# A change to a kernel

A Trainium2 kernel in raw Bass. Each change is traced through the code before it is run; then its result is given, and at the end why.

## The inputs

From the reference program:

~~~python
kernel_name = 'mk_seq_preln_d1_jaxref_r8_f1b352'
~~~

The reference program's inputs, by name, type and shape:

~~~text
L0_attn_x: float32 [8, 512, 128]
L0_attn_g: float32 [1]
L0_attn_uv_w: float32 [640, 128]
L0_attn_gamma: float32 [2, 128]
L0_attn_beta: float32 [2, 128]
L0_attn_w_rel: float32 [255]
L0_attn_o_w: float32 [128, 256]
L0_attn_res_scale: float32 [128]
L0_ffn_gamma: float32 [128]
L0_ffn_beta: float32 [128]
L0_ffn_Wr: float32 [128, 8]
L0_ffn_br: float32 [8]
L0_ffn_W1: float32 [8, 128, 512]
L0_ffn_b1: float32 [8, 512]
L0_ffn_W2: float32 [8, 512, 128]
L0_ffn_b2: float32 [8, 128]
~~~

## The kernel

This version passes the check below. Parts that the changes do not touch are left out, as marked.

~~~python
import concourse.bass as bass
from concourse import mybir
from contextlib import ExitStack
BATCH, L, D, S, E = 8, 512, 128, 128, 256
NE, F, TOPK = 8, 512, 2
P = 128
T = L // P
NT = BATCH * T
ROWS = BATCH * L
REGION = ROWS + P
SLOTS = NE * REGION + P
NSLOT = 16
FIRST, OLD = 5, 6
NA = FIRST * L * TOPK // P - (NE - 1)
NB1 = (OLD * L * TOPK - NA * P + NE * (P - 1)) // P
NB2 = ((OLD + 1) * L * TOPK - NA * P + NE * (P - 1)) // P
LV = 3
NBLK = ROWS * TOPK // P + NE - 1
NB = NBLK - NA
RW = D + 2
NOWHERE = ROWS * TOPK + 808
EPS = 1e-5
POOL_A, POOL0, ROPE, SOFT, TOP, POS = 9, 22, 4, 10, 3, 6
SEG_AT = 8
TABA, TAIL_AT, TABB = 16, 2, 22
HALF = S // 2
PARTS = ((0, 0), (0, 1), (1, 0))
MID_AT, XN_AT, ROUTER_AT, EXP_AT, PREFIX_AT, COUNT_AT = 2, 3, 5, 7, 8, 10
SCATTER_AT, TAILS_AT, ADD_AT, RES_AT = 11, 29, 61, 4
WROW = F + D + T
def build_layer(nc, x, g, uv_w, gamma, beta, w_rel, o_w, res_scale, ffn_gamma, ffn_beta,
                Wr, br, W1, b1, W2, b2, rope_cos, rope_sin, out):
    f32, f32r, u32, i32 = mybir.dt.float32, mybir.dt.float32r, mybir.dt.uint32, mybir.dt.int32
    ALU = mybir.AluOpType
    ACT = mybir.ActivationFunctionType
    AX = mybir.AxisListType.X
    slots = nc.dram_tensor("slots", [SLOTS, RW], f32).ap()
    y2 = nc.dram_tensor("y2", [ROWS * TOPK, D], f32).ap()
    w_long = nc.dram_tensor("w_long", [1, 3 * P], f32).ap()
    NREL = w_rel.shape[1]
    ctx = ExitStack()
    with ctx:
        def sb(name, shape, dt=f32):
            return ctx.enter_context(nc.sbuf_tensor(name, shape, dt))
        def sem(name):
            return ctx.enter_context(nc.semaphore(name))
        def ps(name, shape):
            return ctx.enter_context(nc.psum_tensor(name, shape, f32))
        B_xT, B_m = ps("B_xT", [P, 512]), ps("B_m", [P, 512])
        B_uv, B_S, B_o = ps("B_uv", [P, 1024]), ps("B_S", [P, 2, 512]), ps("B_o", [P, 1024])
        B_T = (B_xT[:, 0:P], B_S[:, 0, 0:P])
        B_h = (B_uv[:, 0:F], B_uv[:, F:2 * F])
        B_y = (B_o[:, 0:D], B_o[:, 512:512 + D])
        ident = sb("ident", [P, P])
        flip = sb("flip", [P, P])
        ones = sb("ones", [P, P])
        before = sb("before", [P, P])
# ... lines 58 to 70 left out
        G = sb("G", [P, 2, 2 * P], f32r)
# ... lines 72 to 74 left out
        g_col = sb("g_col", [P, 1])
        cosT = sb("cosT", [P, L])
        sinT = sb("sinT", [P, L])
        res_rep = sb("res_rep", [P, D])
# ... lines 79 to 82 left out
        W1s = sb("W1s", [P, NE, WROW])
        W2s = sb("W2s", [P, NE * F])
        b1_rows = sb("b1_rows", [NE * T, P])
        b1_min = sb("b1_min", [P, NE * T])
        c_rows = sb("c_rows", [2 * NE + 1, D])
# ... lines 88 to 109 left out
        base2 = sb("base2", [P, L])
        gbase = sb("gbase", [P, 2, L])
        t1 = sb("t1", [P, 2, L])
        w_row = th_u[0:1, 0:3 * P]
        t2 = sb("t2", [P, 2, L])
# ... lines 115 to 117 left out
        K = sb("K", [P, T, L])
# ... lines 119 to 156 left out
        seg_off = sb("seg_off", [P, LV * NE + 1])
        seg_step = sb("seg_step", [P, LV * NE])
        tail_pos = sb("tail_pos", [P, NE], i32)
        ge_a = th_u[:, 0:NA * NE].rearrange("p (n e) -> p n e", n=NA)
        gen_a = th_v[:, 0:NA * NE].rearrange("p (n e) -> p n e", n=NA)
        ge_b = th_u[:, 0:NB * LV * NE].rearrange("p (n e) -> p n e", n=NB)
        gen_b = th_v[:, 0:NB * LV * NE].rearrange("p (n e) -> p n e", n=NB)
        blk_e = sb("blk_e", [P, max(NA, NB)])
        blk_s = sb("blk_s", [P, max(NA, NB)])
        blk_r = sb("blk_r", [P, max(NA, NB)])
        row_tab = sb("row_tab", [P, NBLK], i32)
        w_tab = sb("w_tab", [P, NBLK], i32)
        d_tab = sb("d_tab", [P, NBLK], i32)
        xb = sb("xb", [P, NSLOT, RW])
        xbT = sb("xbT", [P, 2, P])
        hT = K[:, 0:2, :]
        W1c = [b[:, :, :].rearrange("p k l -> p (k l)")[:, 0:WROW] for b in (t1, t2, qk, s_rel)]
        yd = sb("yd", [P, 2, D])
        yb = u2[:, :, :].rearrange("p q l -> p (q l)").rearrange("p (n d) -> p n d", n=NSLOT)
        fin = [x_all[:, b * T * TOPK:(b + 1) * T * TOPK, :].rearrange("p (t k) d -> p t k d", k=TOPK) for b in range(4)]
        fin += [w.rearrange("p k l -> p (k l)").rearrange("p (t k d) -> p t k d", t=T, k=TOPK)
                for w in (gbase[:, :, :], th_v[:, :].rearrange("p (k l) -> p k l", k=2))]
        fin += [v2[:, q, :, :].rearrange("p t (k d) -> p t k d", k=TOPK) for q in range(2)]
        s_dve0, s_act0 = sem("setup_dve_step"), sem("table_loaded")
        s_ld_uvw, s_ld_b1, s_ld_small, s_ld_skew = sem("uvw_loaded"), sem("b1_loaded"), sem("small_loaded"), sem("skew_loaded")
        s_w_row, s_ld_rope, s_ld_rep, s_ld_w1 = sem("bias_row_filled"), sem("rope_loaded"), sem("rep_loaded"), sem("w1_loaded")
        s_ld_w2, s_ld_b2 = sem("w2_loaded"), sem("b2_loaded")
        s_ld_g, s_ld_affine, s_ld_last = sem("g_loaded"), sem("ffn_affine_loaded"), sem("last_bias_loaded")
        s_pool0 = sem("pool_constants")
        s_wT_ps, s_wT = sem("weights_transposed_psum"), sem("weights_transposed")
        s_b1_ps, s_b1 = sem("b1T_ps"), sem("b1T_step")
        s_c_ps, s_c_rows, s_d_ps, s_d = sem("c_rows_ps"), sem("c_rows_ready"), sem("d_ps"), sem("d_ready")
        x_loaded = sem("x_loaded")
        ln1_step, ln1_var, ln1_rstd = sem("ln1_step"), sem("ln1_var"), sem("ln1_rstd")
        mr1_ready, rg_ready, xs_ready, z_ready, res_step = sem("mr1_ready"), sem("rg_ready"), sem("xs_ready"), sem("z_ready"), sem("res_step")
        xT_ps, xT_ready, xT_split = sem("xT_ps"), sem("xT_ready"), sem("xT_split")
        proj_ps, silu_done = sem("proj_ps"), sem("silu_done")
        scaled, rope_step = sem("base_scaled"), sem("rope_step")
        s_ps, k_step = sem("scores_ps"), sem("k_step")
        av_ps, gated, ow_ps, x1_ready = sem("av_ps"), sem("gated"), sem("ow_ps"), sem("x1_ready")
        ln2_step, ln2_var, ln2_rstd = sem("ln2_step"), sem("ln2_var"), sem("ln2_rstd")
        sc2_ready, xs2_ready, acc_ready = sem("sc2_ready"), sem("xs2_ready"), sem("acc_ready")
        xn_copied = (sem("xn_copied_even"), sem("xn_copied_odd"))
        xnT_ps, xnT_ready, logit_ps = sem("xnT_ps"), sem("xnT_ready"), sem("logit_ps")
        soft_step, exp_done = sem("softmax_step"), sem("exp_done")
        top_step, prefix_ps, pos_step = sem("top_step"), sem("prefix_ps"), sem("pos_step")
        scattered = (sem("scattered_even"), sem("scattered_odd"))
        cnt_ps, tabA_step, tabB_step = sem("count_ps"), sem("tableA_step"), sem("tableB_step")
        seg_known = sem("segments_step")
        dump_zeroed, tails = sem("dump_zeroed"), sem("tails_zeroed")
        blk_loaded = [sem(f"blk_loaded{n}") for n in range(NSLOT)]
        blk_stored = [sem(f"blk_stored{n}") for n in range(NSLOT)]
        xbT_ps, xbT_ready = sem("xbT_ps"), sem("xbT_ready")
# ... lines 210 to 219 left out
        def after(eng, s, value):
            if not isinstance(value, int) or value > 0:
                eng.wait_ge(s, value)
        def tok(b):
            return bass.ds(b * T, T)
        def apart(eng):
            eng.sem_inc(takes_wait[eng.engine], 1)
        def pipeline(eng):
            def at(t):
                return [b if 0 <= b < BATCH else None for b in (t + 2, t + 1, t, t - 1)] + [t]
            for t in range(1, BATCH):
                yield at(t)
        def loads_of(n):
            return 16 * (n // NSLOT + 1)
        def puts_below(k, end):
            return 16 * len(range(k, end, NSLOT))
        def y2_rows(b):
            return y2[b * L * TOPK:(b + 1) * L * TOPK, :].rearrange("(t p k) d -> p t (k d)", p=P, k=TOPK)
        def out_rows(b):
            return out[b, :, :].rearrange("(t p) d -> p t d", p=P)
        def zero_tails(eng, experts):
            for e in experts:
                row = eng.value_load(tail_pos[0:1, e:e + 1], min_val=0, max_val=SLOTS - 2 * P)
                eng.dma_start(slots[bass.ds(row, P), :], zrow[:, :]).then_inc(tails, 16)
        @block.sync
        def _(sp):
            def load_x(b):
                if b > 0:
                    sp.wait_ge(x_loaded, 16 * b)
                sp.dma_start(x_all[:, b * T:(b + 1) * T, :],
                             x[b, :, :].rearrange("(t p) d -> p t d", p=P)).then_inc(x_loaded, 16)
            load_x(0)
            sp.dma_start(uvw_raw[:, :, :], uv_w.rearrange("(c p) d -> p c d", p=P)).then_inc(s_ld_uvw, 16)
            with nc.allow_non_contiguous_dma(reason="128 words each, once"):
                sp.dma_start(g_col[:, :], g.partition_broadcast(P)).then_inc(s_ld_g, 16)
                sp.dma_start(b1_rows[:, :], b1.rearrange("e (c p) -> (e c) p", p=P)).then_inc(s_ld_b1, 16)
                load_x(1)
                sp.dma_start(cosT[:, :], rope_cos).then_inc(s_ld_rope, 16)
                for lo, hi in ((0, HALF), (HALF, 0)):
                    sp.dma_start(sinT[lo:lo + HALF, :], rope_sin[hi:hi + HALF, :]).then_inc(s_ld_rope, 16)
                sp.dma_start(W2s[:, :].rearrange("p (e c d) -> p e c d", e=NE, c=T),
                             W2.rearrange("e (c p) d -> p e c d", p=P)).then_inc(s_ld_w2, 16)
                for rep, vector in ((res_rep, res_scale), (br_rep, br)):
                    sp.dma_start(rep[:, :], vector.partition_broadcast(P)).then_inc(s_ld_rep, 16)
                load_x(2)
                sp.dma_start(wr_sb[:, :], Wr).then_inc(s_ld_affine, 16)
                sp.dma_start(fg_col[:, :], ffn_gamma.rearrange("(d a) -> d a", a=1)).then_inc(s_ld_affine, 16)
                sp.dma_start(fb_col[:, :], ffn_beta.rearrange("(d a) -> d a", a=1)).then_inc(s_ld_affine, 16)
            sp.dma_start(c_rows[NE + 1:2 * NE + 1, :], b2).then_inc(s_ld_b2, 16)
            sp.dma_start(W1s[:, :, 0:F],
                         W1.rearrange("e h f -> h e f")).then_inc(s_ld_w1, 16)
            for b in range(3, BATCH):
                load_x(b)
            sp.wait_ge(s_pool0, POOL0)
            sp.dma_start(slots[NE * REGION:SLOTS, :], zrow[:, :]).then_inc(dump_zeroed, 16)
            def copy_rows(b):
                sp.wait_ge(xs2_ready, b + 1)
                after(sp, scattered[b % 2], 16 * TOPK * T * (b // 2))
                sp.dma_start(rows[:, b % 2, 1, :, 0:D], rows[:, b % 2, 0, :, 0:D]).then_inc(xn_copied[b % 2], 16)
            for b in range(BATCH - 1):
                copy_rows(b)
            def load_block(n):
                k = n % NSLOT
                row = sp.value_load(row_tab[0:1, n:n + 1], min_val=0, max_val=SLOTS - P)
                sp.dma_start(xb[:, k, :], slots[bass.ds(row, P), :]).then_inc(blk_loaded[k], 16)
            sp.wait_ge(tabA_step, TABA)
            sp.wait_ge(scattered[0], 16 * TOPK * T * ((FIRST + 1) // 2))
            sp.wait_ge(scattered[1], 16 * TOPK * T * (FIRST // 2))
# ... lines 288 to 316 left out
            def last_load(eng, t):
                eng.dma_start(fin[BATCH - 1][:, t].rearrange("p k d -> p (k d)"),
                              y2_rows(BATCH - 1)[:, t, :]).then_inc(late_loaded[t], 16)
            def last_store(eng, t):
                eng.wait_ge(late_step, 2 * t + 2)
                eng.dma_start(out_rows(BATCH - 1)[:, t, :], acc[:, (BATCH - 1) * T + t, :]).then_inc(stored, 16)
# ... lines 323 to 332 left out
        def _(pool):
            pool.memset(ones[:, :], 1.0).then_inc(s_pool0, 1)
            pool.memset(ident[:, :], 0.0).then_inc(s_pool0, 1)
            pool.memset(eye8[:, :, :], 0.0).then_inc(s_pool0, 1)
            pool.memset(flip[:, :], 0.0).then_inc(s_pool0, 1)
            pool.memset(minus_half[:, :], -0.5).then_inc(s_pool0, 1)
            pool.wait_ge(s_pool0, 5)
            pool.affine_select(out=ident[:, :], in_=ident[:, :], compare_op=ALU.not_equal, fill=1.0,
                               base=0, pattern=[[-1, P]], channel_multiplier=1).then_inc(s_pool0, 1)
            pool.affine_select(out=before[:, :], in_=ones[:, :], compare_op=ALU.is_gt, fill=0.0,
# ... lines 343 to 347 left out
            def later_constants():
                pool.memset(upto[:, :, :], 1.0).then_inc(s_pool0, 1)
                pool.memset(zrow[:, :], 0.0).then_inc(s_pool0, 1)
                pool.memset(own[:, :, :], 0.0).then_inc(s_pool0, 1)
                pool.memset(taken[:, 0:1], 0.0).then_inc(s_pool0, 1)
                pool.iota(iota8[:, :], [[1, NE]], 0, 0, allow_small_or_imprecise_dtypes=True).then_inc(s_pool0, 1)
                pool.iota(region8[:, :], [[REGION, NE]], 0, 0, allow_small_or_imprecise_dtypes=True).then_inc(s_pool0, 1)
                pool.iota(blk_id[:, :], [[1, NBLK]], 0, 0, allow_small_or_imprecise_dtypes=True).then_inc(s_pool0, 1)
                pool.iota(blk128[:, :], [[P, NBLK]], 0, 0, allow_small_or_imprecise_dtypes=True).then_inc(s_pool0, 1)
                pool.iota(dest[:, :, :], [[1, TOPK], [TOPK * P, T]], 0, TOPK,
                          allow_small_or_imprecise_dtypes=True).then_inc(s_pool0, 1)
                pool.wait_ge(s_pool0, POOL_A + 9)
                pool.affine_select(out=upto[:, :, :], in_=upto[:, :, :], compare_op=ALU.is_ge, fill=0.0,
                                   base=0, pattern=[[1, LV * NE], [-1, LV * NE]], channel_multiplier=0).then_inc(s_pool0, 1)
                pool.affine_select(out=own[:, :, :], in_=own[:, :, :], compare_op=ALU.not_equal, fill=1.0,
                                   base=0, pattern=[[-1, NE], [0, P]], channel_multiplier=1).then_inc(s_pool0, 1)
                pool.wait_ge(s_pool0, POOL_A + 11)
                pool.affine_select(out=own[:, :, :], in_=own[:, :, :], compare_op=ALU.is_gt, fill=1.0,
                                   base=NE, pattern=[[0, NE], [0, P]], channel_multiplier=-1).then_inc(s_pool0, 1)
                pool.memset(zrow[:, D:D + 1].bitcast(u32), NOWHERE).then_inc(s_pool0, 1)
                pool.wait_ge(s_pool0, POOL0)
            def ln1_pow(b):
                pool.wait_ge(ln1_var, b + 1)
                after(pool, z_ready, b)
                pool.tensor_tensor(rs1[:, :, :], pw1[:, :, :],
                                   minus_half[:, :].rearrange("p (a t) -> p a t", a=2),
                                   ALU.pow).then_inc(ln1_rstd, 1)
            def residual(b, q):
                pool.wait_ge(z_ready, b + 1)
                pool.tensor_tensor(z[:, q % 2], z[:, q % 2], res_rep[:, :].unsqueeze(1).broadcast_to([P, T, D]),
                                   ALU.mult).then_inc(res_step, 1)
                pool.wait_ge(res_step, 2 * b + 1)
                after(pool, x1_ready, b)
                pool.tensor_tensor(res[:, :, :], z[:, q % 2], x_all[:, tok(b), :], ALU.add).then_inc(res_step, 1)
            def ln2_pow(b):
                pool.wait_ge(ln2_var, b + 1)
                pool.tensor_tensor(rs2[:, :, :], pw2[:, :, :],
                                   minus_half[:, :].rearrange("p (a t) -> p a t", a=2),
                                   ALU.pow).then_inc(ln2_rstd, 1)
            def scatter_tile(b, q, c):
                if c == 0:
                    pool.wait_ge(pos_step, POS * (b + 1))
                    pool.wait_ge(soft_step, SOFT * (b + 1))
                    pool.wait_ge(xn_copied[b % 2], 16 * (b // 2 + 1))
                pool.indirect_dma_start(
                    out=slots, out_offset=bass.IndirectOffsetOnAxis(ap=pos[:, q % 2, c:c + 1], axis=0),
                    in_=rows[:, q % 2, c // T, c % T, :], in_offset=None).then_inc(scattered[b % 2], 16)
            def scatter(b, q):
                for c in range(TOPK * T):
                    scatter_tile(b, q, c)
            ln1_pow(0)
            later_constants()
            ln1_pow(1)
            pool.wait_ge(s_ld_rep, 16 * 2)
            ln1_pow(2)
            residual(0, 0)
            for n, p, a, r, q in pipeline(pool):
                if a is not None and n is not None:
                    residual(a, q)
                if r is not None:
                    ln2_pow(r)
                if n is not None:
                    ln1_pow(n)
                if r is not None and r > 0 and n is not None:
                    scatter(r - 1, q)
                if a == BATCH - 2:
                    residual(a, q)
                    scatter(r - 1, q)
                if a == BATCH - 1:
                    scatter(r - 1, q)
            ln2_pow(BATCH - 1)
            scatter(BATCH - 2, BATCH - 2)
            def put(n):
                k = n % NSLOT
                pool.wait_ge(y_ready, n + 1)
                pool.indirect_dma_start(
                    out=y2, out_offset=bass.IndirectOffsetOnAxis(ap=xb[:, k, D:D + 1].bitcast(u32), axis=0),
                    in_=yb[:, k, :], in_offset=None, bounds_check=ROWS * TOPK - 1,
                    oob_is_err=False).then_inc(blk_stored[k], 16)
# ... lines 427 to 431 left out
        def _(act):
# ... lines 433 to 442 left out
            act.wait_ge(s_ld_skew, 32)
            act.dma_start(w_skew[:, :], bass.AP(tensor=w_long.tensor, offset=0,
                                                ap=[[1, P], [1, 2 * P]])).then_inc(s_ld_skew, 16)
            def evac_xT(b, q):
                act.wait_ge(xT_ps, b + 1)
                after(act, proj_ps, 3 * b - 3)
                nc.scalar.activation(xT[:, q % 2, 0, :], B_xT[:, :], ACT.Copy).then_inc(xT_ready, 1)
            def silu(b, n, q):
                act.wait_ge(proj_ps, 3 * b + n + 1)
                if n == 0:
                    after(act, scaled, 2 * b)
                if n == 1:
                    after(act, gated, b - 1)
# ... lines 456 to 460 left out
            def evac_xnT(b):
                act.wait_ge(xnT_ps, b + 1)
                after(act, logit_ps, b)
                after(act, s_ld_affine, 0 if b else 48)
                nc.scalar.activation(xnT[:, :], B_m[:, :], ACT.Identity, bias=fb_col[:, :],
                                     scale=fg_col[:, :]).then_inc(xnT_ready, 1)
            def exps(b):
                act.wait_ge(soft_step, SOFT * b + 3)
                nc.scalar.activation(th[:, :, :], lm[:, :, :], ACT.Tanh, scale=0.5).then_inc(exp_done, 1)
            def tile_affine(outs, ins, scale, bias, each=None):
                for t in range(T):
                    last = nc.scalar.activation(outs(t), ins(t), ACT.Identity, bias=bias[:, t:t + 1],
                                                scale=scale[:, t:t + 1])
                    if each is not None and t < T - 1:
                        last.then_inc(each, 1)
                return last
            def scaled_x(b):
                act.wait_ge(rg_ready, 2 * b + 2)
                after(act, xT_ps, b)
                apart(act)
                tile_affine(lambda t: xs[:, t, :], lambda t: x_all[:, bass.ds(b * T + t, 1), :].rearrange("p a d -> p (a d)"),
                            rg, mrg, xs_ready).then_inc(xs_ready, 1)
            def first_norm(b, q):
                act.wait_ge(mr1_ready, b + 1)
                after(act, res_step, 2 * b - 2)
                apart(act)
                tile_affine(lambda t: z[:, q % 2, t, :], lambda t: x_all[:, bass.ds(b * T + t, 1), :].rearrange("p a d -> p (a d)"),
                            rs1[:, 0, :], mr1).then_inc(z_ready, 1)
            def squares(b, j):
                act.wait_ge(s_ps, 4 * b + j + 1)
                after(act, k_step, 8 * b + 2 * j - 2)
                after(act, s_ld_last, 0 if b else 16)
                nc.scalar.activation(s_rel[:, j % 2, :], B_S[:, j % 2, :], ACT.Relu, bias=w_last[:, :]).then_inc(k_step, 1)
                if j == 0:
                    after(act, av_ps, b)
                act.wait_ge(k_step, 8 * b + 2 * j + 1)
                nc.scalar.activation(K[:, j, :], s_rel[:, j % 2, :], ACT.Square).then_inc(k_step, 1)
            def scale_base(b):
                after(act, s_ld_small, 0 if b else 32)
                act.wait_ge(silu_done, 3 * b + 1)
                after(act, rope_step, ROPE * b - 1)
                for k in range(2):
                    nc.scalar.activation(gbase[:, k, :], base2[:, :], ACT.Identity, bias=gb[:, 1, k:k + 1],
                                         scale=gb[:, 0, k:k + 1]).then_inc(scaled, 1)
            def residual_of_ffn(i):
                act.wait_ge(sc2_ready, i // T + 1)
                act.wait_ge(xs2_ready, i // T + 1)
                nc.scalar.activation(acc[:, i, :], acc[:, i, :], ACT.Identity, bias=mr2[:, i:i + 1],
                                     scale=sc2[:, i:i + 1]).then_inc(acc_ready, 1)
            def evac_d(h):
                act.wait_ge(s_d_ps, h + 1)
                nc.scalar.activation(d_b1[:, 4 * h:4 * h + 4, 0:D], B_m[:, :].rearrange("p (e d) -> p e d", d=D),
                                     ACT.Copy).then_inc(s_d, 1)
            def weights_of(n):
# ... lines 515 to 523 left out
            def block_input(n):
                act.wait_ge(xbT_ps, n + 1)
                after(act, h_ps, n - 1)
                nc.scalar.activation(xbT[:, n % 2, :], B_T[n % 2], ACT.Identity, bias=fb_col[:, :],
                                     scale=fg_col[:, :]).then_inc(xbT_ready, 1)
            def weighted(n):
                act.wait_ge(yd_ready, n + 1)
                nc.scalar.activation(yb[:, n % NSLOT, :], yd[:, n % 2, :], ACT.Copy,
                                     scale=xb[:, n % NSLOT, D + 1:D + 2]).then_inc(y_ready, 1)
# ... lines 533 to 578 left out
                if n is not None:
                    silu(n, 0, q)
            for n in range(NBLK + 2):
                if n + 2 < NBLK:
                    weights_of(n + 2)
                if n >= 2:
                    weighted(n - 2)
                if n + 2 < NBLK:
                    block_input(n + 2)
                if n == XN_AT:
                    evac_xnT(BATCH - 1)
                if n % 2 == 0 and RES_AT <= n < RES_AT + 2 * NT:
                    residual_of_ffn((n - RES_AT) // 2)
                if n == EXP_AT:
                    exps(BATCH - 1)
            for k in range(NSLOT):
                act.wait_ge(blk_stored[k], puts_below(k, NBLK))
            for t in (1, 3):
                act.dma_start(fin[BATCH - 1][:, t].rearrange("p k d -> p (k d)"),
                              y2_rows(BATCH - 1)[:, t, :]).then_inc(late_loaded[t], 16)
            for t in (1, 3):
                act.wait_ge(late_step, 2 * t + 2)
                act.dma_start(out_rows(BATCH - 1)[:, t, :], acc[:, (BATCH - 1) * T + t, :]).then_inc(stored, 16)
        @block.tensor
        def _(te):
            te.wait_ge(s_pool0, POOL_A)
            te.wait_ge(s_ld_uvw, 32)
            for c in range(4):
                last = nc.tensor.transpose(B_uv[:, c * P:(c + 1) * P], uvw_raw[:, c, :], ident[:, :])
            nc.tensor.transpose(B_uv[:, 4 * P:5 * P], uvw_raw[:, 4, :], ident[:, :])
            for c in range(2):
                last = nc.tensor.transpose(B_uv[:, 640 + c * P:768 + c * P], ow_raw[:, c * P:(c + 1) * P], ident[:, :])
            last.then_inc(s_wT_ps, 1)
            te.wait_ge(s_ld_b1, 16)
            nc.tensor.transpose(B_m[:, 0:NE * T], b1_rows[:, :], ident[0:NE * T, 0:NE * T]).then_inc(s_b1_ps, 1)
            def bias_window():
                te.wait_ge(s_ld_skew, 48)
                for s in range(2):
                    d = 1 - s
                    last = nc.tensor.matmul(B_o[:, s * P:(s + 1) * P], w_skew[:, d * P:(d + 1) * P], flip[:, :],
                                            start=True, stop=True)
                last.then_inc(s_wT_ps, 1)
            def constant_rows(experts):
                if 0 in experts:
                    te.wait_ge(s_b1, 4)
                    te.wait_ge(s_ld_w2, 16)
                for e in experts:
                    for c in range(T):
                        i = e * T + c
                        last = nc.tensor.matmul(B_m[0:NE + 1, P:2 * P], b1_cols[:, i, :], W2s[:, i * D:(i + 1) * D],
                                                start=(i == 0), stop=(i == NE * T - 1))
                if NE - 1 in experts:
                    last.then_inc(s_c_ps, 1)
            def constants_of(h):
                if h == 0:
                    te.wait_ge(s_c_rows, 1)
                    te.wait_ge(s_pool0, POOL0)
                    te.wait_ge(s_ld_b2, 16)
                after(te, s_d, h)
                for i in range(4):
                    last = nc.tensor.matmul(B_m[:, i * D:(i + 1) * D], own[:, 4 * h + i, :], c_rows[:, :],
                                            start=True, stop=True)
                last.then_inc(s_d_ps, 1)
            def transpose_x(b):
                after(te, silu_done, 3 * b - 2)
                for t in range(T):
                    te.wait_ge(xs_ready, T * b + t + 1)
                    last = nc.tensor.transpose(B_xT[:, t * P:(t + 1) * P], xs[:, t, :], ident[:, :])
                last.then_inc(xT_ps, 1)
            def project_base(b, q):
                te.wait_ge(xT_split, b + 1)
                for k, (w_part, x_part) in enumerate(PARTS):
                    last = nc.tensor.matmul(B_xT[:, :], uvT[:, w_part, 4 * P:5 * P], xT[:, q % 2, x_part, :],
                                            start=(k == 0), stop=(k == len(PARTS) - 1))
                last.then_inc(proj_ps, 1)
            def project_u(b, q):
                after(te, silu_done, 3 * b)
                for c in range(2):
                    for k, (w_part, x_part) in enumerate(PARTS):
                        last = nc.tensor.matmul(B_uv[:, c * 512:(c + 1) * 512], uvT[:, w_part, c * P:(c + 1) * P],
                                                xT[:, q % 2, x_part, :], start=(k == 0), stop=(k == len(PARTS) - 1))
                last.then_inc(proj_ps, 1)
            def project_v(b, q):
                te.wait_ge(silu_done, 3 * b + 2)
                for t in range(T):
                    for k, (x_part, w_part) in enumerate(PARTS):
                        last = nc.tensor.matmul(B_uv[:, t * E:(t + 1) * E], xT[:, q % 2, x_part, t * P:(t + 1) * P],
                                                uvT[:, w_part, E:2 * E], start=(k == 0), stop=(k == len(PARTS) - 1))
                last.then_inc(proj_ps, 1)
            def scores(b):
                te.wait_ge(rope_step, ROPE * (b + 1))
                for j in range(T):
                    if not isinstance(b, int) or 4 * b + j >= 2:
                        te.wait_ge(k_step, 8 * b + 2 * j - 3)
                    varies = (2 - j) * P
                    last = nc.tensor.matmul(B_S[:, j % 2, :], qk[:, 1, j * P:(j + 1) * P], qk[:, 0, :],
                                            start=True, stop=True)
                    if varies > 0:
                        for part in range(2):
                            last = nc.tensor.matmul(B_S[:, j % 2, L - varies:], ident_r[:, :], G[:, part, 0:varies],
                                                    start=False, stop=(part == 1), skip_group_check=True)
                    last.then_inc(s_ps, 1)
            def attend(b, q, tiles):
                if 0 in tiles:
                    te.wait_ge(silu_done, 3 * b + 3)
                    after(te, x1_ready, b)
                for j in tiles:
                    te.wait_ge(k_step, 8 * b + 2 * j + 2)
                    for c in range(2):
                        last = nc.tensor.matmul(B_o[:, c * 512:(c + 1) * 512], v2[:, q % 2, j, c * P:(c + 1) * P],
                                                K[:, j, :], start=(j == 0), stop=(j == T - 1))
                if T - 1 in tiles:
                    last.then_inc(av_ps, 1)
            def output(b):
                te.wait_ge(gated, b + 1)
                for t in range(T):
                    for c in range(2):
                        last = nc.tensor.matmul(B_o[:, t * P:(t + 1) * P], go[:, c, t * P:(t + 1) * P], owT[:, c, :],
                                                start=(c == 0), stop=(c == 1))
                last.then_inc(ow_ps, 1)
            def transpose_xn(b, q):
                after(te, pos_step, POS * (b - 1) + 1)
                if b == 0:
                    te.wait_ge(s_d, 2)
                te.wait_ge(xs2_ready, b + 1)
                for t in range(T):
                    last = nc.tensor.transpose(B_m[:, t * P:(t + 1) * P], rows[:, q % 2, 0, t, 0:D], ident[:, :])
                last.then_inc(xnT_ps, 1)
            def router(b):
                te.wait_ge(xnT_ready, b + 1)
                for t in range(T):
                    last = nc.tensor.matmul(B_m[:, t * NE:(t + 1) * NE], xnT[:, t * P:(t + 1) * P], wr_sb[:, :],
                                            start=True, stop=True)
                last.then_inc(logit_ps, 1)
            def prefix(b):
                te.wait_ge(top_step, TOP * (b + 1))
                nc.tensor.matmul(B_m[:, 0:T * NE], before_r[:, :], sel[:, :, :], start=True, stop=False)
                for t in range(T - 1):
                    nc.tensor.matmul(B_m[:, (t + 1) * NE:T * NE], ones_r[:, :],
                                     sel[:, t, :].unsqueeze(1).broadcast_to([P, T - 1 - t, NE]),
                                     start=False, stop=False, skip_group_check=True)
                last = nc.tensor.matmul(B_m[:, 0:T * NE], ones_r[:, :], selcum[:, :].unsqueeze(1).broadcast_to([P, T, NE]),
                                        start=False, stop=True)
                last.then_inc(prefix_ps, 1)
            def count(i, batches):
                te.wait_ge(pos_step, POS * batches)
                nc.tensor.matmul(B_m[:, 0:NE], ones_r[:, :], selcum[:, :], start=True, stop=True).then_inc(cnt_ps, 1)
            def block_rows(n):
                te.wait_ge(blk_loaded[n % NSLOT], loads_of(n))
                after(te, xbT_ready, n - 1)
                if n == 0:
                    te.wait_ge(silu_done, 3 * BATCH)
                if n == 1:
                    te.wait_ge(k_step, 8 * BATCH - 3)
                nc.tensor.transpose(B_T[n % 2], xb[:, n % NSLOT, 0:D], ident[:, :]).then_inc(xbT_ps, 1)
            def hidden(n):
                te.wait_ge(W1c_ready, n + 1)
                te.wait_ge(xbT_ready, n + 1)
                after(te, h_ready, n - 1)
                for c in range(T):
                    last = nc.tensor.matmul(B_h[n % 2][:, c * P:(c + 1) * P], W1c[n % 4][:, c * P:(c + 1) * P],
                                            xbT[:, n % 2, :], start=True, stop=True)
                last.then_inc(h_ps, 1)
            def expert_out(n):
                w = te.value_load(w_tab[0:1, n:n + 1], min_val=0, max_val=(NE - 1) * F)
                te.wait_ge(h_ready, n + 1)
                after(te, yd_ready, n - 1)
                if n == 0:
                    te.wait_ge(x1_ready, BATCH)
                for c in range(T):
                    last = nc.tensor.matmul(B_y[n % 2], hT[:, n % 2, c * P:(c + 1) * P],
                                            W2s[:, bass.ds(w + c * D, D)], start=(c == 0), stop=(c == T - 1))
                last.then_inc(y_ps, 1)
            transpose_x(0)
            bias_window()
            te.wait_ge(s_wT, 2)
            project_base(0, 0)
            project_u(0, 0)
            constant_rows((0, 1))
            project_v(0, 0)
            constant_rows((2,))
            te.wait_ge(s_wT, 4)
            scores(0)
            transpose_x(1)
            constant_rows((3, 4))
            project_base(1, 1)
            project_u(1, 1)
            constant_rows((5, 6, 7))
            attend(0, 0, (0, 1))
            constants_of(0)
            transpose_x(2)
            attend(0, 0, (2,))
            constants_of(1)
            attend(0, 0, (3,))
            project_v(1, 1)
            project_base(2, 2)
            output(0)
            for n, p, a, r, q in pipeline(te):
                if a == BATCH - 2:
                    count(0, FIRST)
                if a == BATCH - 1:
                    count(1, OLD)
                scores(a)
                if p is not None:
                    project_u(p, q + 1)
                attend(a, q, (0, 1))
                if a == BATCH - 2:
# ... lines 786 to 827 left out
        def _(dve):
            def chain(s, total, b):
                count = [0]
                def link(ins, wait=True):
                    count[0] += 1
                    assert count[0] <= total
                    ins.then_inc(s, 1)
                    if wait:
                        dve.wait_ge(s, total * b + count[0])
                return link
            tt, ts, stt = nc.vector.tensor_tensor, nc.vector.tensor_scalar, nc.vector.scalar_tensor_tensor
            cp, red = nc.vector.tensor_copy, nc.vector.tensor_reduce
            def scan_constants():
                dve.wait_ge(s_pool0, POOL_A)
                cp(ones_r[:, :], ones[:, :])
                cp(before_r[:, :], before[:, :])
                ts(selcum[:, :], ones[:, 0:NE], 0.0, None, ALU.mult).then_inc(s_dve0, 1)
            def bias_row():
                dve.wait_ge(s_ld_skew, 16)
                cp(w_row[:, NREL:], w_row[:, NREL - 1:NREL].broadcast_to([1, 3 * P - NREL])).then_inc(s_w_row, 1)
            def weights_high():
                dve.wait_ge(s_wT_ps, 1)
                cp(uvT[:, 0, :], B_uv[:, 0:640]).then_inc(s_wT, 1)
            def weights_low():
                dve.wait_ge(s_wT, 1)
                tt(uvT[:, 1, :], B_uv[:, 0:640], uvT[:, 0, :].bitcast(f32), ALU.subtract)
                cp(owT[:, :, :], B_uv[:, 640:896].rearrange("p (c d) -> p c d", c=2)).then_inc(s_wT, 1)
            def expert_bias():
                dve.wait_ge(s_b1_ps, 1)
                ts(d_b1[:, :, D:D + T], B_m[:, 0:NE * T].rearrange("p (e c) -> p e c", e=NE), -1.0, None,
                   ALU.mult).then_inc(s_b1, 1)
                ts(b1_min[:, :], B_m[:, 0:NE * T], 0.0, None, ALU.min).then_inc(s_b1, 1)
                ts(b1_cols[:, :, NE:NE + 1].rearrange("p i m -> p (i m)"), B_m[:, 0:NE * T], 0.0, None,
                   ALU.max).then_inc(s_b1, 1)
                dve.wait_ge(s_b1, 2)
                ecm = [P, NE, T, NE]
                tt(b1_cols[:, :, 0:NE].rearrange("p (e c) m -> p e c m", c=T),
                   b1_min[:, :].rearrange("p (e c) -> p e c", c=T).unsqueeze(3).broadcast_to(ecm),
                   eye8[:, :, :].unsqueeze(2).broadcast_to(ecm), ALU.mult).then_inc(s_b1, 1)
            def bias_window():
                dve.wait_ge(s_wT_ps, 2)
                cp(ident_r[:, :], ident[:, :])
                dve.wait_ge(s_ld_last, 16)
                ts(G[:, 0, :], B_o[:, 0:2 * P], w_last[:, :], None, ALU.subtract).then_inc(s_wT, 1)
                dve.wait_ge(s_wT, 3)
                stt(G[:, 1, :], B_o[:, 0:2 * P], w_last[:, :], G[:, 0, :].bitcast(f32), ALU.subtract,
                    ALU.subtract).then_inc(s_wT, 1)
            def ln1_stats(b):
                link = chain(ln1_step, 3, b)
                dve.wait_ge(x_loaded, 16 * b + 16)
                for t in range(T):
                    last = nc.vector.bn_stats(st1[:, t, :], x_all[:, bass.ds(b * T + t, 1), :].rearrange("p a d -> p (a d)"))
                link(last)
                apart(dve)
                for t in range(T):
                    last = nc.vector.bn_aggr(mv1[:, t, :], st1[:, t, :])
                link(last)
                ts(pw1[:, 0, :], mv1[:, :, 1], EPS, None, ALU.add)
                link(ts(c1[:, :], mv1[:, :, 1], EPS * EPS, EPS ** 3, ALU.mult, ALU.add))
                tt(pw1[:, 1, :], mv1[:, :, 1], c1[:, :], ALU.max).then_inc(ln1_var, 1)
            def ln1_apply(b):
                dve.wait_ge(ln1_rstd, b + 1)
                after(dve, z_ready, b)
                stt(mr1[:, :], mv1[:, :, 0], -1.0, rs1[:, 0, :], ALU.mult, ALU.mult).then_inc(mr1_ready, 1)
                after(dve, xs_ready, T * b)
                ts(rg[:, :], rs1[:, 1, :], g_col[:, :], None, ALU.mult).then_inc(rg_ready, 1)
                dve.wait_ge(rg_ready, 2 * b + 1)
                stt(mrg[:, :], mv1[:, :, 0], -1.0, rg[:, :], ALU.mult, ALU.mult).then_inc(rg_ready, 1)
            def xT_rest(b, q):
                dve.wait_ge(xT_ready, b + 1)
                tt(xT[:, q % 2, 1, :], B_xT[:, :], xT[:, q % 2, 0, :].bitcast(f32), ALU.subtract).then_inc(xT_split, 1)
            both = [P, 2, L]
            def rope_cos(b):
                dve.wait_ge(s_ld_rope, 48)
                dve.wait_ge(scaled, 2 * b + 2)
                after(dve, rope_step, ROPE * b)
                tt(t1[:, :, :], gbase[:, :, :], cosT[:, :].unsqueeze(1).broadcast_to(both),
                   ALU.mult).then_inc(rope_step, 1)
            def rope_sin(b):
                after(dve, rope_step, ROPE * b)
                dve.wait_ge(scaled, 2 * b + 2)
                for lo, hi in ((0, HALF), (HALF, 0)):
                    tt(t2[lo:lo + HALF, :, :], gbase[hi:hi + HALF, :, :],
                       sinT[hi:hi + HALF, :].unsqueeze(1).broadcast_to([HALF, 2, L]), ALU.mult).then_inc(rope_step, 1)
            def rope_sum(b):
                dve.wait_ge(rope_step, ROPE * b + 3)
                after(dve, s_ps, 4 * b)
                tt(qk[:, :, :], t1[:, :, :], t2[:, :, :], ALU.add).then_inc(rope_step, 1)
            def gate(b, q):
                dve.wait_ge(av_ps, b + 1)
                after(dve, ow_ps, b)
                tt(go[:, :, :], B_o[:, :].rearrange("p (c l) -> p c l", c=2),
                   u2[:, q % 2, :].rearrange("p (c l) -> p c l", c=2), ALU.mult).then_inc(gated, 1)
            def ln2_stats(b):
                link = chain(ln2_step, 2, b)
                dve.wait_ge(ow_ps, b + 1)
                dve.wait_ge(res_step, 2 * b + 2)
                x1 = acc[:, tok(b), :]
                stt(x1, B_o[:, 0:T * D].rearrange("p (t d) -> p t d", t=T), 1.0 / S, res[:, :, :],
                    ALU.mult, ALU.add).then_inc(x1_ready, 1)
# ... lines 928 to 937 left out
            def ln2_apply(b, q):
                dve.wait_ge(ln2_rstd, b + 1)
                ts(sc2[:, tok(b)], rs2[:, 0, :], 1.0, None, ALU.add)
                stt(mr2[:, tok(b)], mv2[:, :, 0], -1.0, rs2[:, 0, :], ALU.mult, ALU.mult).then_inc(sc2_ready, 1)
                after(dve, scattered[b % 2], 16 * TOPK * T * (b // 2))
                for t in range(T):
                    last = ts(rows[:, q % 2, 0, t, 0:D], acc[:, b * T + t, :], mv2[:, t, 0:1], rs2[:, 1, t:t + 1],
                              ALU.subtract, ALU.mult)
                last.then_inc(xs2_ready, 1)
            def logits(b):
                link = chain(soft_step, SOFT, b)
                dve.wait_ge(logit_ps, b + 1)
                link(tt(lg[:, :, 0:NE], B_m[:, 0:T * NE].rearrange("p (t e) -> p t e", t=T),
                        br_rep[:, :].unsqueeze(1).broadcast_to([P, T, NE]), ALU.add))
                for t in range(T):
# ... lines 953 to 958 left out
                link(last)
                return link
            def softmax(b, q, link):
                dve.wait_ge(exp_done, b + 1)
                link(ts(em[:, :, :], th[:, :, :], -1.0, 1.0, ALU.mult, ALU.add))
                link(nc.vector.reciprocal(em[:, :, :], em[:, :, :]))
                link(stt(ex[:, :, :], th[:, :, :], 1.0, em[:, :, :], ALU.add, ALU.mult))
                link(red(sm[:, :], ex[:, :, 0:NE], AX, ALU.add))
                link(nc.vector.reciprocal(ri[:, :], sm[:, :]))
                link(tt(rows[:, q % 2, :, :, D + 1:D + 2].rearrange("p k t a -> p t (k a)"), ex[:, :, NE:NE + TOPK],
                        ri[:, :].unsqueeze(2).broadcast_to([P, T, TOPK]), ALU.mult), wait=False)
            def top(b):
                link = chain(top_step, TOP, b)
                ktne = [P, TOPK, T, NE]
                link(cp(idf[:, :, :], i8[:, :, 0:TOPK].rearrange("p t k -> p k t")))
                link(tt(pick[:, :, :, :], iota8[:, :].unsqueeze(1).unsqueeze(1).broadcast_to(ktne),
                        idf[:, :, :].unsqueeze(3).broadcast_to(ktne), ALU.is_equal))
                link(tt(sel[:, :, :], pick[:, 0, :, :], pick[:, 1, :, :], ALU.add), wait=False)
            def positions(b, q):
                link = chain(pos_step, POS, b)
                dve.wait_ge(prefix_ps, b + 1)
                link(tt(pe[:, :, :], B_m[:, 0:T * NE].rearrange("p (t e) -> p t e", t=T),
                        region8[:, :].unsqueeze(1).broadcast_to([P, T, NE]), ALU.add))
                link(red(ssum[:, :], sel[:, :, :].bitcast(f32).rearrange("p t e -> p e t"), AX, ALU.add))
# ... lines 983 to 990 left out
            def table_a():
                count = [0]
                def tab(ins):
                    count[0] += 1
                    ins.then_inc(tabA_step, 1)
                    dve.wait_ge(tabA_step, count[0])
                    return count[0]
                pne = [P, NA, NE]
                dve.wait_ge(cnt_ps, 1)
                tab(cp(cnt[:, :], B_m[:, 0:NE]))
                yield
                tab(cp(cnt_i[:, 0, :], cnt[:, :]))
# ... lines 1003 to 1019 left out
            def segments():
                count = [0]
                def link(ins):
                    count[0] += 1
                    ins.then_inc(seg_known, 1)
                    dve.wait_ge(seg_known, count[0])
                dve.wait_ge(cnt_ps, 2)
                link(cp(cnt[:, :], B_m[:, 0:NE]))
                yield
                link(ts(cnt_i[:, 1, :], cnt[:, :], float(P - 1), None, ALU.add))
# ... lines 1030 to 1035 left out
                dve.wait_ge(cnt_ps, 3)
                link(cp(cnt[:, :], B_m[:, 0:NE]))
                assert count[0] == SEG_AT
                yield
# ... lines 1040 to 1045 left out
            def last_residual(q):
                dve.wait_ge(z_ready, BATCH)
                tt(z[:, q % 2], z[:, q % 2], res_rep[:, :].unsqueeze(1).broadcast_to([P, T, D]),
                   ALU.mult).then_inc(res_step, 1)
                dve.wait_ge(res_step, 2 * BATCH - 1)
                tt(res[:, :, :], z[:, q % 2], x_all[:, tok(BATCH - 1), :], ALU.add).then_inc(res_step, 1)
            def table_b():
                count = [0]
                def tab(ins):
                    count[0] += 1
                    ins.then_inc(tabB_step, 1)
                    dve.wait_ge(tabB_step, count[0])
                    return count[0]
                pns = [P, NB, LV * NE]
                dve.wait_ge(cnt_ps, 4)
                tab(cp(cnt[:, :], B_m[:, 0:NE]))
                assert tab(tt(tail_pos[:, :], cnt[:, :], region8[:, :], ALU.add)) == TAIL_AT
                tab(ts(cnt_i[:, 0, :], cnt[:, :], float(P - 1), None, ALU.add))
# ... lines 1064 to 1087 left out
                tab(ts(w_tab[:, NA:], blk_s[:, 0:NB], float(NE - 1), float(F), ALU.min, ALU.mult))
                assert tab(ts(d_tab[:, NA:], blk_s[:, 0:NB], float(NE - 1), float(WROW), ALU.min, ALU.mult)) == TABB
                yield
            def hidden_relu(n):
                dve.wait_ge(h_ps, n + 1)
                after(dve, y_ps, n - 1)
                if n == 0:
                    dve.wait_ge(av_ps, BATCH)
                tt(hT[:, n % 2, :].rearrange("p (c r) -> p c r", c=T), B_h[n % 2].rearrange("p (c r) -> p c r", c=T),
                   W1c[n % 4][:, F + D:F + D + T].unsqueeze(2).broadcast_to([P, T, P]), ALU.max).then_inc(h_ready, 1)
            def expert_sum(n):
                dve.wait_ge(y_ps, n + 1)
                after(dve, y_ready, n - 1)
                tt(yd[:, n % 2, :], B_y[n % 2], W1c[n % 4][:, F:F + D], ALU.add).then_inc(yd_ready, 1)
            def add_choice(i):
                b, k = i // TOPK, i % TOPK
                a = acc[:, b * T:(b + 1) * T, :]
                if k == 0:
                    dve.wait_ge(acc_ready, T * (b + 1))
                    dve.wait_ge(fin_loaded[b], 16)
                else:
                    dve.wait_ge(fin_step, i)
                tt(a, a, fin[b][:, :, k, :], ALU.add).then_inc(fin_step, 1)
            bias_row()
            ln1_stats(0)
            scan_constants()
            weights_high()
            dve.wait_ge(s_ld_g, 16)
            ln1_apply(0)
            weights_low()
            expert_bias()
            xT_rest(0, 0)
            bias_window()
            ln1_stats(1)
            rope_cos(0)
            rope_sin(0)
            ln1_apply(1)
            rope_sum(0)
            ln1_stats(2)
            xT_rest(1, 1)
            ln1_apply(2)
            rope_cos(1)
            dve.wait_ge(s_c_ps, 1)
            cp(c_rows[0:NE + 1, :], B_m[0:NE + 1, P:2 * P]).then_inc(s_c_rows, 1)
            rope_sin(1)
            rope_sum(1)
            xT_rest(2, 2)
            gate(0, 0)
            ln2_stats(0)
            dve.wait_ge(s_dve0, 1)
            dve.wait_ge(s_pool0, POOL0)
            dve.wait_ge(s_ld_rep, 16 * 2)
            first_table, rest = table_a(), segments()
            for n, p, a, r, q in pipeline(dve):
                if n is not None:
                    ln1_stats(n)
                if a == BATCH - 2:
# ... lines 1145 to 1208 left out
_INS = ["L0_attn_x", "L0_attn_g", "L0_attn_uv_w", "L0_attn_gamma", "L0_attn_beta", "L0_attn_w_rel",
        "L0_attn_o_w", "L0_attn_res_scale", "L0_ffn_gamma", "L0_ffn_beta", "L0_ffn_Wr", "L0_ffn_br",
        "L0_ffn_W1", "L0_ffn_b1", "L0_ffn_W2", "L0_ffn_b2"]
def rope_tables():
    import numpy as np
    inv_freq = np.float32(10000.0) ** (np.arange(HALF, dtype=np.float32) / np.float32(HALF))
    angle = (np.arange(L, dtype=np.float32)[None, :] * inv_freq[:, None]).astype(np.float64)
    cos, sin = np.cos(angle).astype(np.float32), np.sin(angle).astype(np.float32)
    return np.concatenate([cos, cos]), np.concatenate([-sin, sin])
def kernel(**inputs):
    import numpy as np
# ... lines 1220 to 1225 left out
    args = [nc.dram_tensor(name, a.shape, mybir.dt.from_np(a.dtype), kind="ExternalInput").ap()
            for name, a in arrays.items()]
    out = nc.dram_tensor("out", (BATCH, L, D), mybir.dt.float32, kind="ExternalOutput").ap()
    build_layer(nc, *args, out)
    r = run_bass_kernel_spmd(nc, [arrays], core_ids=[0])
    return r.results[0]["out"]
~~~

## The check

Each version is built for the chip and then run in the instruction-level simulator with its race detector on. The run must end, and the outputs must be finite and agree with the reference within bounds. A version can fail by a data race, a semaphore race, a deadlock, NaN or inf, wrong values, a read of memory that it has not written, or a refusal by the build. The simulator fills memory that was never written with NaN and refuses most reads of bytes that still belong to an earlier tile. The race detector takes semaphore waits and drains, with what follows from them, as order. Queue order serves between TensorE's matmuls and transposes, except in the row-tile case below; on another engine it does not order a compute instruction's write after an earlier compute instruction's read, whatever the distance. It also counts as data races, when nothing orders them, two engines on one PSUM bank and 32-partition quadrant, reads included; two matmuls from different row tiles of one tiling mode into one bank and quadrant; and two Pool instructions in which different Q7 cores both read or both write the same 16 partitions, the cores being counted from each operand's start partition. A wait on an engine's compute instruction covers its earlier compute instructions. Most reads of SBUF or PSUM bytes last written under another tensor's name are refused, padding included.

## Change 1, to the kernel above

~~~diff
--- before.py
+++ after.py
@@ -180,7 +180,7 @@
         s_dve0, s_act0 = sem("setup_dve_step"), sem("table_loaded")
         s_ld_uvw, s_ld_b1, s_ld_small, s_ld_skew = sem("uvw_loaded"), sem("b1_loaded"), sem("small_loaded"), sem("skew_loaded")
         s_w_row, s_ld_rope, s_ld_rep, s_ld_w1 = sem("bias_row_filled"), sem("rope_loaded"), sem("rep_loaded"), sem("w1_loaded")
-        s_ld_w2, s_ld_b2 = sem("w2_loaded"), sem("b2_loaded")
+        s_ld_w2_first, s_ld_w2, s_ld_b2 = sem("w2_first_loaded"), sem("w2_loaded"), sem("b2_loaded")
         s_ld_g, s_ld_affine, s_ld_last = sem("g_loaded"), sem("ffn_affine_loaded"), sem("last_bias_loaded")
         s_pool0 = sem("pool_constants")
         s_wT_ps, s_wT = sem("weights_transposed_psum"), sem("weights_transposed")
@@ -251,14 +251,17 @@
             load_x(0)
             sp.dma_start(uvw_raw[:, :, :], uv_w.rearrange("(c p) d -> p c d", p=P)).then_inc(s_ld_uvw, 16)
             with nc.allow_non_contiguous_dma(reason="128 words each, once"):
+                sp.dma_start(b1_rows[:, :], b1.rearrange("e (c p) -> (e c) p", p=P)).then_inc(s_ld_b1, 16)
                 sp.dma_start(g_col[:, :], g.partition_broadcast(P)).then_inc(s_ld_g, 16)
-                sp.dma_start(b1_rows[:, :], b1.rearrange("e (c p) -> (e c) p", p=P)).then_inc(s_ld_b1, 16)
+                def load_W2(lo, hi, loaded):
+                    sp.dma_start(W2s[:, lo * F:hi * F].rearrange("p (e c d) -> p e c d", e=hi - lo, c=T),
+                                 W2[lo:hi].rearrange("e (c p) d -> p e c d", p=P)).then_inc(loaded, 16)
+                load_W2(0, 2, s_ld_w2_first)
                 load_x(1)
                 sp.dma_start(cosT[:, :], rope_cos).then_inc(s_ld_rope, 16)
                 for lo, hi in ((0, HALF), (HALF, 0)):
                     sp.dma_start(sinT[lo:lo + HALF, :], rope_sin[hi:hi + HALF, :]).then_inc(s_ld_rope, 16)
-                sp.dma_start(W2s[:, :].rearrange("p (e c d) -> p e c d", e=NE, c=T),
-                             W2.rearrange("e (c p) d -> p e c d", p=P)).then_inc(s_ld_w2, 16)
+                load_W2(2, NE, s_ld_w2)
                 for rep, vector in ((res_rep, res_scale), (br_rep, br)):
                     sp.dma_start(rep[:, :], vector.partition_broadcast(P)).then_inc(s_ld_rep, 16)
                 load_x(2)
@@ -396,8 +399,9 @@
                 for c in range(TOPK * T):
                     scatter_tile(b, q, c)
             ln1_pow(0)
+            ln1_pow(1)
+            pool.wait_ge(rope_step, ROPE)
             later_constants()
-            ln1_pow(1)
             pool.wait_ge(s_ld_rep, 16 * 2)
             ln1_pow(2)
             residual(0, 0)
@@ -602,6 +606,8 @@
         @block.tensor
         def _(te):
             te.wait_ge(s_pool0, POOL_A)
+            te.wait_ge(s_ld_b1, 16)
+            nc.tensor.transpose(B_m[:, 0:NE * T], b1_rows[:, :], ident[0:NE * T, 0:NE * T]).then_inc(s_b1_ps, 1)
             te.wait_ge(s_ld_uvw, 32)
             for c in range(4):
                 last = nc.tensor.transpose(B_uv[:, c * P:(c + 1) * P], uvw_raw[:, c, :], ident[:, :])
@@ -609,8 +615,6 @@
             for c in range(2):
                 last = nc.tensor.transpose(B_uv[:, 640 + c * P:768 + c * P], ow_raw[:, c * P:(c + 1) * P], ident[:, :])
             last.then_inc(s_wT_ps, 1)
-            te.wait_ge(s_ld_b1, 16)
-            nc.tensor.transpose(B_m[:, 0:NE * T], b1_rows[:, :], ident[0:NE * T, 0:NE * T]).then_inc(s_b1_ps, 1)
             def bias_window():
                 te.wait_ge(s_ld_skew, 48)
                 for s in range(2):
@@ -621,6 +625,8 @@
             def constant_rows(experts):
                 if 0 in experts:
                     te.wait_ge(s_b1, 4)
+                    te.wait_ge(s_ld_w2_first, 16)
+                if 2 in experts:
                     te.wait_ge(s_ld_w2, 16)
                 for e in experts:
                     for c in range(T):
@@ -749,14 +755,15 @@
                     last = nc.tensor.matmul(B_y[n % 2], hT[:, n % 2, c * P:(c + 1) * P],
                                             W2s[:, bass.ds(w + c * D, D)], start=(c == 0), stop=(c == T - 1))
                 last.then_inc(y_ps, 1)
+            constant_rows((0,))
             transpose_x(0)
             bias_window()
             te.wait_ge(s_wT, 2)
             project_base(0, 0)
             project_u(0, 0)
-            constant_rows((0, 1))
+            constant_rows((1,))
+            constant_rows((2,))
             project_v(0, 0)
-            constant_rows((2,))
             te.wait_ge(s_wT, 4)
             scores(0)
             transpose_x(1)
@@ -898,7 +905,13 @@
                 tt(xT[:, q % 2, 1, :], B_xT[:, :], xT[:, q % 2, 0, :].bitcast(f32), ALU.subtract).then_inc(xT_split, 1)
             both = [P, 2, L]
             def rope_cos(b):
-                dve.wait_ge(s_ld_rope, 48)
+                if b == 0:
+                    dve.wait_ge(s_ld_rope, 48)
+                    for k in range(2):
+                        dve.wait_ge(scaled, k + 1)
+                        last = tt(t1[:, k, :], gbase[:, k, :], cosT[:, :], ALU.mult)
+                    last.then_inc(rope_step, 1)
+                    return
                 dve.wait_ge(scaled, 2 * b + 2)
                 after(dve, rope_step, ROPE * b)
                 tt(t1[:, :, :], gbase[:, :, :], cosT[:, :].unsqueeze(1).broadcast_to(both),
@@ -1111,11 +1124,11 @@
             bias_row()
             ln1_stats(0)
             scan_constants()
-            weights_high()
+            expert_bias()
             dve.wait_ge(s_ld_g, 16)
             ln1_apply(0)
+            weights_high()
             weights_low()
-            expert_bias()
             xT_rest(0, 0)
             bias_window()
             ln1_stats(1)
~~~

### Trace

1. The hunks, in order.
   - Semaphores: `s_ld_w2_first` is added beside `s_ld_w2`.
   - SP: the `b1_rows` load goes before `g_col`. The W2 load is split into experts 0-1 (`s_ld_w2_first`) and 2-7 (`s_ld_w2`), both into `W2s`.
   - Pool: `ln1_pow(1)` goes ahead of `later_constants()`, with `pool.wait_ge(rope_step, ROPE)` between them.
   - TensorE: the b1 transpose into `B_m[:, 0:32]` goes ahead of the uvw transposes.
   - `constant_rows`: waits on the first W2 part for expert 0 and on the second for expert 2.
   - TensorE schedule: expert 0 runs before `transpose_x(0)`; experts 1 and 2 run before `project_v(0, 0)`.
   - DVE `rope_cos(0)`: two half instructions on `t1`, `gbase` and one increment of `rope_step`.
   - DVE schedule: `expert_bias` goes before `ln1_apply(0)`, and `weights_high` after it.

2. Semaphores. The printed list holds about a hundred, 32 of them `blk_*`, and ten unprinted lines may add some. The Trainium skill's overview page gives 256 per core. Some of these are reserved; one more likely fits.

3. W2 split. `load_W2(0, 2, ...)` writes columns 0 to 1023, viewed as e=2, c=4, d=128, from `W2[0:2]` viewed `p e c d` = 128, 2, 4, 128. `load_W2(2, 8, ...)` writes columns 1024 to 4095 with e=6. Together they tile the 4096 columns without overlap. Each semaphore has one DMA and is awaited at its full 16.

4. Does any W2 read precede its load? Expert 0 reads columns 0-511 and expert 1 reads 512-1023, behind `te.wait_ge(s_ld_w2_first, 16)`. Expert 2 starts at 1024, behind `if 2 in experts: te.wait_ge(s_ld_w2, 16)`. The calls are (0,), (1,), (2,), (3, 4), (5, 6, 7), so the second wait is always passed before expert 3. `expert_out` reads W2s on the same TensorE, much later. Covered.

5. b1 transpose. It needs `ident`, behind `s_pool0` POOL_A, and `b1_rows`, behind `s_ld_b1` 16; both waits now stand directly in front. The uvw transposes keep `s_ld_uvw` 32 and still end in `s_wT_ps` 1. The bias window still gives the second increment.

6. Can `constant_rows((0,))` meet a DVE read in bank B_m? `expert_bias` reads `B_m[:, 0:32]` three times and increments `s_b1` to 3; the `b1_cols` product makes 4. TensorE waits `s_b1` 4, so all three reads and both `b1_cols` writes are complete. After that no printed DVE line touches B_m until `dve.wait_ge(s_c_ps, 1)`. No bank conflict.

7. The accumulation in `B_m[0:9, 128:256]`: i=0 has start=True, i=1 to 31 have False, and i=31 stops. Between parts TensorE now writes B_xT, B_o, B_uv and B_S, never B_m; `constants_of(0)` still comes after expert 7 and waits `s_c_rows`. The clear at i=0 drops bits of the transposed b1 columns, but not data, and those columns are already consumed. Sums stay whole.

8. DVE in `expert_bias`: `eye8` is constant data from Pool. `scan_constants` has waited POOL_A=9; five memsets and two visible selects precede it, the rest being in lines 343-347, left out. The placement after `scan_constants` is the same side of that wait as before. `dve.wait_ge(s_b1, 2)` covers `b1_min` before its read.

9. Which DVE self-waits vanish by the move? The `s_b1` 2 wait used to sit after `weights_low`. What follows now is `xT_rest`, which touches B_xT and `xT`, and `bias_window`, which touches `ident_r` and `G`; neither shares bytes with `uvT` or `owT`. `weights_high` to `weights_low` keeps `dve.wait_ge(s_wT, 1)`. TensorE's `s_wT` 2 covers the unincremented `uvT[:, 1]` write and every B_uv read before `project_u(0, 0)` overwrites it.

10. The next overwrite of `mv1`, last read by `mrg` in `ln1_apply(0)`: `ln1_stats(1)` first writes `st1`, then waits `ln1_step` 4, which covers all earlier DVE work, then writes `mv1`. Ordered.

11. Start-up cycle? TensorE waits for `s_b1` 4 before `transpose_x(0)`. DVE gets there from the x load, POOL_A, the skew start and `s_b1_ps`, which TensorE gives before that wait. `ln1_apply(0)` needs `ln1_rstd` 1 from Pool's first call. `weights_high` needs `s_wT_ps` 1, which precedes `constant_rows((0,))` in the queue. No loop.

12. Pool: `ln1_pow(1)` rewrites `rs1`, and the POOL0 self-wait that separated it from `ln1_pow(0)` has gone. Is the write-after-write still ordered? It waits `ln1_var` 2, given by DVE after `ln1_apply(0)` waited `ln1_rstd` 1. The same chain covers DVE's reads of `rs1`. ACT's read of `rs1` in `first_norm(0)` is covered by `z_ready` 1. Ordered.

13. Can Pool's wait for `rope_step` 4 deadlock? The four increments are: `rope_cos(0)` one, `rope_sin(0)` two, `rope_sum(0)` one. `ln1_apply(1)` stands before the last and needs `ln1_rstd` 2, from the `ln1_pow(1)` that now precedes the wait. Left after the wait, that would have been a cycle; here it is not. `ln1_stats(2)` comes after `rope_sum(0)`.

14. Does anything before `rope_sum(0)` need POOL0? TensorE first waits POOL0 in `constants_of(0)`, after `scores(0)`. DVE waits it after `ln2_stats(0)`. SP waits it after all input loads. `scale_base(0)` needs `s_ld_small` and `silu_done` 1. The ACT schedule, lines 433-442 and 533-578, is left out and not guessed at. Expert 2's wait on the larger W2 load stands after `project_u(0, 0)` and depends on no compute.

15. Is the wait a semaphore race? Only DVE increments `rope_step`, and its fourth increment follows its own wait for 3. Value 4 has one meaning.

16. `rope_cos(0)`: k=0 waits `scaled` 1 and reads `gbase[:, 0]`; k=1 waits 2. ACT may be writing `gbase[:, 1]` during k=0, which is disjoint. All operands are [128, 512]. The increment on k=1 also covers k=0, so `rope_sum`'s wait for 3 covers both halves of `t1`, and `scale_base(1)`, waiting 3, cannot overwrite `gbase` early. For b>0 the path is the old one; the `s_ld_rope` wait has been passed.

17. Late constants: `later_constants` keeps its own counts 9+9, 9+11 and 22, and printed consumers (`own`, `zrow`) wait POOL0. Unprinted aliases of `b1_cols` or these constants are left out and carry no finding.

18. No fault follows from the printed lines. The riskiest new access is Pool's second write of `rs1` without its old self-wait, closed by `pool.wait_ge(ln1_var, b + 1)` through DVE's `ln1_rstd` wait. The riskiest new wait, `rope_step` 4, is closed by `ln1_pow(1)` standing before it. The forecast is a pass.

Verdict before the run: it passes the check (chance of passing: 88 in 100).

### Result

The version passed the check. It also gave the right result on a Trainium2 chip.

## Why change 1 passed

A near version failed with a semaphore race:

~~~text
SemaphoreRace: PE (I-4026) waits for semaphore $110 w2_loaded >= 16, which can be met by SP (I-56) (incremented it to 16) and also by SP (I-62) (incremented it to 32): on hardware the wait may pass after either.
~~~

From that version to this one:

~~~diff
--- before.py
+++ after.py
@@ -181,5 +181,5 @@
         s_ld_uvw, s_ld_b1, s_ld_small, s_ld_skew = sem("uvw_loaded"), sem("b1_loaded"), sem("small_loaded"), sem("skew_loaded")
         s_w_row, s_ld_rope, s_ld_rep, s_ld_w1 = sem("bias_row_filled"), sem("rope_loaded"), sem("rep_loaded"), sem("w1_loaded")
-        s_ld_w2, s_ld_b2 = sem("w2_loaded"), sem("b2_loaded")
+        s_ld_w2_first, s_ld_w2, s_ld_b2 = sem("w2_first_loaded"), sem("w2_loaded"), sem("b2_loaded")
         s_ld_g, s_ld_affine, s_ld_last = sem("g_loaded"), sem("ffn_affine_loaded"), sem("last_bias_loaded")
         s_pool0 = sem("pool_constants")
@@ -254,13 +254,13 @@
                 sp.dma_start(b1_rows[:, :], b1.rearrange("e (c p) -> (e c) p", p=P)).then_inc(s_ld_b1, 16)
                 sp.dma_start(g_col[:, :], g.partition_broadcast(P)).then_inc(s_ld_g, 16)
-                def load_W2(lo, hi):
+                def load_W2(lo, hi, loaded):
                     sp.dma_start(W2s[:, lo * F:hi * F].rearrange("p (e c d) -> p e c d", e=hi - lo, c=T),
-                                 W2[lo:hi].rearrange("e (c p) d -> p e c d", p=P)).then_inc(s_ld_w2, 16)
-                load_W2(0, 2)
+                                 W2[lo:hi].rearrange("e (c p) d -> p e c d", p=P)).then_inc(loaded, 16)
+                load_W2(0, 2, s_ld_w2_first)
                 load_x(1)
                 sp.dma_start(cosT[:, :], rope_cos).then_inc(s_ld_rope, 16)
                 for lo, hi in ((0, HALF), (HALF, 0)):
                     sp.dma_start(sinT[lo:lo + HALF, :], rope_sin[hi:hi + HALF, :]).then_inc(s_ld_rope, 16)
-                load_W2(2, NE)
+                load_W2(2, NE, s_ld_w2)
                 for rep, vector in ((res_rep, res_scale), (br_rep, br)):
                     sp.dma_start(rep[:, :], vector.partition_broadcast(P)).then_inc(s_ld_rep, 16)
@@ -626,7 +626,7 @@
                 if 0 in experts:
                     te.wait_ge(s_b1, 4)
+                    te.wait_ge(s_ld_w2_first, 16)
+                if 2 in experts:
                     te.wait_ge(s_ld_w2, 16)
-                if 2 in experts:
-                    te.wait_ge(s_ld_w2, 32)
                 for e in experts:
                     for c in range(T):
~~~

The place where the change could most easily break is the split of the W2 load into two DMAs that may both be in flight. Each part has its own semaphore: `load_W2(0, 2, s_ld_w2_first)` and `load_W2(2, NE, s_ld_w2)`. TensorE waits `te.wait_ge(s_ld_w2_first, 16)` for expert 0 and `te.wait_ge(s_ld_w2, 16)` for expert 2, so each wait asks for the full count of the only DMA on its semaphore.

In the near version both parts increment `s_ld_w2`, and the waits are 16 and 32. The message names PE I-4026 waiting for `w2_loaded` >= 16, which SP I-56 or SP I-62 can meet. The deciding rule is in the message, and the Trainium skill's DMA page gives its ground: engines of one DMA finish independently, and with two DMAs on one semaphore the later one's early completions can fill the count before the earlier one has landed. Matmuls on W2 columns 0 to 1023 could then read bytes not yet loaded. That harm on a chip was not run for the near version.

The other risk, Pool waiting for `rope_step` 4, holds because `ln1_pow(1)` stands before it.

The trace in hindsight. The forecast was right. Step 3 decided it: "Each semaphore has one DMA and is awaited at its full 16"; step 4 placed the waits before the reads. Step 13 closed the cycle through `ln1_rstd`.

Step 10's value also stands: the first link of `chain(ln1_step, 3, 1)` waits for 3 * 1 + 1 = 4. Step 11's order of the skew start and steps 14 and 17 rest partly on left-out lines of the ACT schedule and of the constants; the pass settles those doubts for the checker, and the chip run gave the right result too.

To carry over. When one DMA load is split so that consumers can start on the first part, check that each part that is awaited separately and can be in flight with another has its own semaphore, awaited at its full count before the first read of that part.
